# A change to a kernel

A Trainium2 kernel in Tile for eight cores. Each change is traced through the code before it is run; then its result is given, and at the end why.

## The inputs

From the reference program:

~~~python
kernel_name = 'mk_macaron_d1_jaxref_r4_24a286'
~~~

The reference program's inputs, by name, type and shape, before any split over the cores:

~~~text
L0_attn_x: bfloat16 [2, 2048, 256]
L0_attn_Wq: bfloat16 [256, 256]
L0_attn_bq: bfloat16 [256]
L0_attn_Wk: bfloat16 [256, 256]
L0_attn_bk: bfloat16 [256]
L0_attn_Wv: bfloat16 [256, 256]
L0_attn_bv: bfloat16 [256]
L0_attn_Wo: bfloat16 [256, 256]
L0_attn_bo: bfloat16 [256]
L0_ffn_gate_w: bfloat16 [16, 256]
L0_ffn_Wg: bfloat16 [16, 512, 256]
L0_ffn_Wu: bfloat16 [16, 512, 256]
L0_ffn_Wd: bfloat16 [16, 256, 512]
L0_ffn_Ws_g: bfloat16 [512, 256]
L0_ffn_Ws_u: bfloat16 [512, 256]
L0_ffn_Ws_d: bfloat16 [256, 512]
~~~

## The kernel

This version passes the check below. Parts that the changes do not touch are left out, as marked.

~~~python
import numpy as np
import ml_dtypes
import concourse.bass as bass
from concourse import mybir
from concourse.libnrt import (
    PhysicalAddress,
    get_dma_mask_from_physical,
    logical_to_physical_core_id,
)
from concourse.kernels.custom_comms.operand import DstId, remote_transfer
BF = mybir.dt.bfloat16
F32 = mybir.dt.float32
I32 = mybir.dt.int32
U32 = mybir.dt.uint32
U16 = mybir.dt.uint16
I16 = mybir.dt.int16
F16 = mybir.dt.float16
A = mybir.AluOpType
ACTF = mybir.ActivationFunctionType
AX = mybir.AxisListType
PSUM = bass.MemoryType.PSUM
P = 128
NT = 16
D = 256
FF = 512
T = 16
STEPS = (2048, 128, 8, 1, 16)
EPS = 1e-5
G4 = ("core_b", "hbm")
SAFE = 64.0
def input_shard_spec():
    return {
        "L0_attn_x": ("core_a", None, None),
        "L0_attn_Wq": (G4, None),
        "L0_attn_Wk": (G4, None),
        "L0_attn_Wv": (G4, None),
        "L0_attn_bq": (G4,),
        "L0_attn_bk": (G4,),
        "L0_ffn_Wg": (G4, None, None),
        "L0_ffn_Wu": (G4, None, None),
        "L0_ffn_Wd": (G4, None, None),
    }
def _consts():
# ... lines 44 to 50 left out
    f["iota16"] = np.tile(np.arange(16, dtype=np.float32), (P, 1))
# ... lines 52 to 97 left out
    tok = np.tile(np.arange(16)[None, :] * P + p[:, None], (1, 4))
    row, exp = np.arange(P) // 4, np.arange(P) % 4
    same = (exp[:, None] == exp[None, 0:64]).astype(np.float32)
# ... lines 101 to 104 left out
def _pack(d, np_dt):
    off, cols, c = {}, [], 0
    for k, v in d.items():
        off[k] = (c, v.shape[1])
        cols.append(v)
        c += v.shape[1]
    return off, np.concatenate(cols, 1).astype(np_dt), c
NODE = 128
NOSYNC = mybir.DependencyInfo(mybir.DependencyClass.NoSync, mybir.DependencyReason.SCHED_ONLY)
SYNC = mybir.DependencyInfo(mybir.DependencyClass.Sync, mybir.DependencyReason.DATA)
def _phys(lg, node_id):
    return logical_to_physical_core_id(lg, node_id, trn_type="TRN2")
def exchange(tc, sends, outs, expect, after=(), to=None):
# ... lines 118 to 120 left out
    ) as cc:
        same = [_phys(l, 0) for l in range(NODE)] == [_phys(l, 1) for l in range(NODE)]
        for arm in tc.SwitchCoreId([mybir.EngineType.Pool], n=NODE if same else 4 * NODE):
# ... lines 124 to 127 left out
            for i, piece in enumerate(sends(me)):
# ... lines 129 to 147 left out
                if trs:
                    sent = cc.remote_dma_fused(trs)
                    for d in after:
                        tc.add_manual_dep(sent.ins, d.name, SYNC, reason="sends what these accumulate")
# ... lines 152 to 159 left out
def kernel(tc, ins, outs):
    nc = tc.nc
    V, S, G, PE, SP = nc.vector, nc.scalar, nc.gpsimd, nc.tensor, nc.sync
# ... lines 163 to 179 left out
    with es:
        cst = es.enter_context(tc.tile_pool(name="cst", bufs=1))
        pers = es.enter_context(tc.tile_pool(name="pers", bufs=1))
        x_sb = pers.tile([P, NT, D], BF, name="x_sb", tag="rec")
        xv = x.rearrange("(j p) d -> p j d", p=P)
        idb = cst.tile([P, P], BF, name="idb")
        SP.dma_start(out=idb[:], in_=idram[:])
        g_sb = cst.tile([16, D], BF, name="g_sb")
# ... lines 188 to 192 left out
        cb = cst.tile([P, bn], BF, name="cb")
        cf = cst.tile([P, fn], F32, name="cf")
        x_own = pers.tile([P, 4, D], BF, name="x_own")
# ... lines 196 to 199 left out
        ch = cst.tile([P, hn], F16, name="ch")
        def F(k):
            o, n = foff[k]
            return cf[:, o : o + n]
        def B(k):
            o, n = boff[k]
            return cb[:, o : o + n]
        def H(k):
            o, n = hoff[k]
            return ch[:, o : o + n]
        ident = idb[:]
        iox = cst.tile([P, 2, 16, 32], I16, name="iox")
        thr16 = cst.tile([P, len(STEPS), T, 4], I16, name="thr16")
        mhalf = cst.tile([P, 4], F32, name="mhalf")
        G.memset(mhalf[:], -0.5)
        ones = cst.tile([P, P], BF, name="ones")
        V.memset(ones[:], 1.0)
        zero512 = cst.tile([P, 512], BF, name="zero512")
        V.memset(zero512[:], 0.0)
        rank_read = cst.tile([P, 1], BF, name="rank_read")
        V.tensor_copy(out=rank_read[:], in_=ones[:, bass.ds(own_v, 1)])
        wT = es.enter_context(tc.tile_pool(name="wT", bufs=1))
        sm = es.enter_context(tc.tile_pool(name="sm", bufs=2))
        work = es.enter_context(tc.tile_pool(name="work", bufs=2))
        wes = contextlib.ExitStack()
        wst = wes.enter_context(tc.tile_pool(name="wst", bufs=2))
        for o_, i_ in ((cf, fdram), (ch, hdram), (cb, bdram)):
            SP.dma_start(out=o_[:], in_=i_[:])
        def load(eng, out, in_):
            d = eng.dma_start(out=out, in_=in_)
            tc.add_manual_dep(d.ins, xload.name, SYNC, reason="the token rows come first")
        wgT = wT.tile([P, 4, 2, FF], BF, name="wgT")
        wuT = wT.tile([P, 4, 2, FF], BF, name="wuT")
        wdT = wT.tile([P, 4, 4, D], BF, name="wdT")
        wsgT = wT.tile([P, 2, FF], BF, name="wsgT")
        wsuT = wT.tile([P, 2, FF], BF, name="wsuT")
        wsdT = wT.tile([P, 4, D], BF, name="wsdT")
        def load_t(out, in_):
            d = SP.dma_start_transpose(out=out, in_=in_)
            tc.add_manual_dep(d.ins, xload.name, SYNC, reason="the token rows come first")
# ... lines 240 to 246 left out
        tab = [nc.dram_tensor(f"tab{i}", [2048, 264], U16) for i in range(2)]
        accd = [nc.dram_tensor(f"accd{i}", [2048, D], BF) for i in range(2)]
        zero = cst.tile([P, D], BF, name="zero")
        G.memset(zero[:], 0.0)
        wqkT = wT.tile([P, 2, 2, P], BF, name="wqkT")
        wvT = wT.tile([P, 2, 64], BF, name="wvT")
        woT = wT.tile([P, 4, D + 32], BF, name="woT")
        bqk_pad = wT.tile([P, 2], F32, name="bqk_pad")
        btot = wT.tile([1, D + 32], BF, name="btot")
        gT = wT.tile([P, 2, 16], BF, name="gT")
        gTf = wT.tile([P, 2, 16], F32, name="gTf")
        gs = wT.tile([P, 16], F32, name="gs")
        def chain(after, inst):
            if after is not None:
                tc.add_manual_dep(inst.ins, after.name, NOSYNC, reason="the engine takes the work in this order")
            return inst.ins
        def ln_stats(src, n):
            st = sm.tile([P, n, 6], F32, name=f"st{n}")
            mv = sm.tile([P, n, 2], F32, name=f"mv{n}")
            sd = sm.tile([P, n], F32, name=f"sd{n}")
            r = sm.tile([P, n], F32, name=f"rstd{n}")
            q = 4 if n == NT else 2
            for j in range(n):
                V.bn_stats(out=st[:, j], in_=src[:, j])
                stats_done = V.bn_aggr(out=mv[:, j], in_=st[:, j]).ins
                if j % q == q - 1:
                    c = slice(j + 1 - q, j + 1)
                    i_ = G.tensor_scalar(out=sd[:, c], in0=mv[:, c, 1], scalar1=EPS, scalar2=None, op0=A.add)
                    if j >= q:
                        tc.add_manual_dep(i_.ins, powed.name, NOSYNC, reason="one after the other")
                    powed = G.tensor_tensor(out=r[:, c], in0=sd[:, c], in1=mhalf[:, 0:q], op=A.pow).ins
            return mv, r, stats_done, powed
        def neg_mean(mv, r, n, after):
            nm = sm.tile([P, n], F32, name=f"nm{n}")
            chain(after, V.scalar_tensor_tensor(out=nm[:], in0=mv[:, :, 0], scalar=-1.0, in1=r[:], op0=A.mult, op1=A.mult))
            return nm
        def warm(ps, n, after, **kw):
            t = ps.tile([P, 3, 512] if kw["tag"] == "S" else [P, 1, 512], F32, name="warm", **kw)[:, 0]
            for _ in range(n):
                after = chain(after, PE.matmul(t, ones[:], zero512[:], start=True, stop=True, skip_group_check=True))
            return after
        def transpose_w2(ps, src, dst, eng, after=None):
            t = ps.tile([P, 2, FF], BF, tag="tr", bufs=2, name="trt")
            for kd in range(2):
                for f in range(4):
                    after = chain(after, PE.transpose(t[:, kd, f * P : f * P + P], src[:, f, kd * P : kd * P + P], ident))
            eng(dst, t[:])
            return after
        def transpose_wd(ps, src, dst, eng, after=None):
            t = ps.tile([P, 4, D], BF, tag="tr", bufs=2, name="trt")
            for f in range(4):
                for kd in range(2):
                    after = chain(after, PE.transpose(t[:, f, kd * P : kd * P + P], src[:, kd, f * P : f * P + P], ident))
            eng(dst, t[:])
            return after
        def softmax16(lg, raw, mean, g_sum, rs, n):
# ... lines 303 to 305 left out
            mx = sm.tile([P, n], F32, name=f"mx{n}")
            V.tensor_reduce(out=mx[:], in_=lg, axis=AX.X, op=A.max)
            V.tensor_tensor(out=lg, in0=lg, in1=bc(mx[:]), op=A.subtract)
            scaled = V.tensor_tensor(out=lg, in0=lg, in1=bc(rs), op=A.mult).ins
            S.activation(out=lg, in_=lg, func=ACTF.Exp)
            sm_ = sm.tile([P, n], F32, name=f"sum{n}")
            V.tensor_reduce(out=sm_[:], in_=lg, axis=AX.X, op=A.add)
            V.reciprocal(out=sm_[:], in_=sm_[:])
            return sm_, scaled
        def topk(ps, sc, between):
            TH = lambda step: thr16[:, STEPS.index(step)]
            small = lambda name, dt=I16: sm.tile([P, NT, 4], dt, name=name)
            nbc = lambda n: n.unsqueeze(1).to_broadcast([P, NT, 4])
            key = small("key")
            V.tensor_scalar(out=key[:], in0=sc, scalar1=32768.0, scalar2=32767.0, op0=A.mult, op1=A.min)
            mm = None
            def count(k, hi, hstep, lo, lstep, TL, mm):
                ch = work.tile([P, NT, T, 4], BF, name="ch")
                cl = work.tile([P, NT, TL, 4], BF, name=f"cl{TL}")
                at_ = ps.tile([64, TL, 4], F32, tag="e", bufs=2, name="at_")
                v = None
                for j0, j1 in ((0, 10), (10, NT)):
                    v = chain(v, V.tensor_tensor(
                        out=ch[:, j0:j1], in0=hi[:, j0:j1].unsqueeze(2).to_broadcast([P, j1 - j0, T, 4]),
                        in1=TH(hstep).unsqueeze(1).to_broadcast([P, j1 - j0, T, 4]), op=A.is_ge,
                    ))
                    if j0 == 0 and callable(lo):
                        lo, v = lo(v)
                for j0, j1 in ((0, 10), (10, NT)):
                    v = chain(v, V.tensor_tensor(
                        out=cl[:, j0:j1], in0=lo[:, j0:j1].unsqueeze(2).to_broadcast([P, j1 - j0, TL, 4]),
                        in1=TH(lstep)[:, 0:TL].unsqueeze(1).to_broadcast([P, j1 - j0, TL, 4]), op=A.is_ge,
                    ))
                    for j in range(j0, j1):
                        mm = chain(mm, PE.matmul(
                            at_[:].rearrange("p t e -> p (t e)"), ch[:, j].rearrange("p t e -> p (t e)"),
                            cl[:, j].rearrange("p t e -> p (t e)"), start=(j == 0), stop=(j == NT - 1),
                        ))
                ats = sm.tile([64, TL, 4], F16, name=f"ats{TL}")
# ... lines 345 to 347 left out
                cnt = ps.tile([64, TL, 4], F32, tag="e", bufs=2, name="cnt")
                mm = chain(mm, PE.matmul(cnt[:], H("here")[0:64], ats[:], start=True, stop=False))
                mm = chain(mm, PE.matmul(
                    cnt[:], H("above")[0:64], ats[:, 0:1].to_broadcast([64, TL, 4]), start=False, stop=True
                ))
                ind = sm.tile([64, TL, 4], F16, name=f"ind{TL}")
                tot = sm.tile([64, 1], F16, name="tot")
# ... lines 355 to 358 left out
                n = ps.tile([P, 4], F32, tag="e", bufs=2, name="n")
                mm = chain(mm, PE.matmul(n[:], tot[:].to_broadcast([64, P]), H("exp")[0:64], start=True, stop=True))
                return n[:], between(k, mm, v)
            nib = small("nib")
# ... lines 363 to 368 left out
            cut = small("cut")
            V.tensor_scalar(out=cut[:], in0=off[:], scalar1=128.0, scalar2=127.0, op0=A.add, op1=A.min)
            def low(step, src, dst):
                def f(v):
                    return dst, chain(v, V.tensor_scalar(out=dst[:], in0=src[:], scalar1=step, scalar2=None, op0=A.bitwise_and))
                return f
# ... lines 375 to 378 left out
            key = small("key")
            V.tensor_scalar(out=key[:], in0=fine[:], scalar1=255.0, scalar2=0.0, op0=A.min, op1=A.max)
            n, mm = count(2, key, 16, low(15, key, small("nib")), 1, 16, mm)
            kv = key[:].rearrange("p j e -> p e j")
            M = sm.tile([P, 4, 2, NT], BF, name="M")
            for i, op in enumerate((A.is_gt, A.is_equal)):
                V.scalar_tensor_tensor(
                    out=M[:, :, i], in0=kv, scalar=1.0, in1=n.unsqueeze(2).to_broadcast([P, 4, NT]), op0=A.add, op1=op
                )
            mf = M[:].rearrange("p e c j -> p (e c j)")
            run = sm.tile([P, P], BF, name="run")
            V.tensor_tensor_scan(out=run[:], data0=F("half"), data1=mf, initial=0.0, op0=A.mult, op1=A.add)
            cs = ps.tile([P, P], F32, tag="e", bufs=2, name="cs")
            PE.matmul(cs[:], B("trim1"), mf, start=True, stop=False)
            mm = PE.matmul(cs[:], ones[:], run[:], start=False, stop=True).ins
            rank = sm.tile([P, 4, 2, NT], F32, name="rank")
            V.tensor_tensor(out=rank[:].rearrange("p e c j -> p (e c j)"), in0=cs[:], in1=mf, op=A.mult)
            pos = sm.tile([P, 4, NT], I16, name="pos")
            V.scalar_tensor_tensor(out=pos[:], in0=rank[:, :, 0], scalar=-1.0, in1=rank[:, :, 1], op0=A.add, op1=A.add)
            return pos, mm
        def route(ps, pos, e0):
            pf = pos[:, e0 : e0 + 2].rearrange("p e j -> p (e j)")
            dig = sm.tile([P, 2, 32], I16, name="dig")
            for i, m in enumerate((-16, 15)):
                V.tensor_scalar(out=dig[:, i], in0=pf, scalar1=m, scalar2=None, op0=A.bitwise_and)
            hot = work.tile([P, 2, 16, 32], F16, name="hot", bufs=2)
# ... lines 405 to 408 left out
            Bl = work.tile([P, 16, 32], F16, name="Bl", bufs=2)
# ... lines 410 to 412 left out
            t16 = ps.tile([16, 2, 16], F32, tag="e", bufs=2, name="t16")
            for e in range(2):
                for j in range(NT):
                    c = 16 * e + j
                    PE.matmul(t16[:, e], hot[:, 0, :, c], Bl[:, :, c], start=(j == 0), stop=(j == NT - 1))
            t16s = sm.tile([16, 32], F16, name="t16s")
            V.tensor_copy(out=t16s[:], in_=t16[:].rearrange("p a b -> p (a b)"))
            sp = ps.tile([P, 2, 32], F32, tag="e", bufs=2, name="sp")
            for k in range(2):
                spread = PE.matmul(sp[:, k], H("spread")[0:16, k * P : k * P + P], t16s[:], start=True, stop=True)
            pr = sm.tile([P, 4, 16], F32, name="pr")
            V.tensor_tensor(
# ... lines 425 to 427 left out
            idx = sm.tile([P, 2, 2], I32, name="idx", bufs=4)
            with nc.allow_low_precision("a sum with one nonzero term"):
                last = V.tensor_reduce(out=idx[:].rearrange("p k e -> p (k e)"), in_=pr[:], axis=AX.X, op=A.add)
            return idx, last.ins, spread.ins
        def ffn(ps, stage, sc, xs, xo, base, done, between=None, idle=None, nwarm=0):
            def glu_half(xT, wg, wu, n, h, f0, after):
                step = 512 // n
                gp = ps.tile([P, step, n], F32, tag="g", bufs=2, name="gp")
                up = ps.tile([P, step, n], F32, tag="u", bufs=2, name="up")
# ... lines 437 to 442 left out
                ga = work.tile([P, step, n], BF, name="ga", bufs=3)
# ... lines 444 to 446 left out
            hs = work.tile([P, 4, 512], BF, name="hs", bufs=1)
            half = []
            def shared_piece(i, after):
                f0 = i // 2
                if i % 2 == 0:
                    half[:] = [
                        ps.tile([P, 512], F32, tag="g", bufs=2, name="gp"), ps.tile([P, 512], F32, tag="u", bufs=2, name="up")
                    ]
                for kd in range(2):
                    after = chain(after, PE.matmul(
                        half[i % 2][:], (wsgT, wsuT)[i % 2][:, kd, f0 * P : f0 * P + P], xs[:, kd], start=(kd == 0), stop=(kd == 1),
                    ))
                if i % 2:
                    ga = work.tile([P, 2, 256], BF, name="ga", bufs=3)
                    gv = ga[:].rearrange("p a b -> p (a b)")
                    S.activation(out=gv, in_=half[0][:], func=ACTF.Gelu)
                    late.append((f0, gv, half[1]))
                return after
            late = []
            def shared_mult(after):
                while late:
                    f0, gv, up = late.pop()
                    chain(after, V.scalar_tensor_tensor(out=hs[:, f0], in0=gv, scalar=0.5, in1=up[:], op0=A.mult, op1=A.mult))
            if between is None:
                def between(k, after, compared):
                    shared_mult(compared)
                    for i in (2 * k, 2 * k + 1):
                        after = shared_piece(i, after)
                    return warm(ps, 2, after, tag="tr", bufs=2)
# ... lines 476 to 481 left out
            for e0 in (0, 2):
                idx, routed, PE_last = route(ps, pos, e0)
                idxs += [idx[:, :, 0:1], idx[:, :, 1:2]]
                for e in range(2):
                    for k in range(2):
                        t = work.tile([P, 264], U16, name="xg", bufs=8)
# ... lines 488 to 492 left out
            if xs is None:
                xs, mm = xo(sorted_)
                for i in range(6):
                    mm = shared_piece(i, mm)
                    shared_mult(None)
            else:
                mm = warm(ps, 10, PE_last, tag="g", bufs=2)
            def rows(e, mm, dv):
                tp = ps.tile([P, 2, 256], BF, tag="tr", bufs=2, name="tp")
                for kd in range(2):
                    for k in range(2):
                        mm = chain(
                            mm, PE.transpose(tp[:, kd, k * P : k * P + P], xg[2 * e + k][:, kd * P : kd * P + P].bitcast(BF), ident)
                        )
                xgT = work.tile([P, 2, 256], BF, name="xgT")
                return mm, chain(dv, V.tensor_copy(out=xgT[:], in_=tp[:])), xgT
            scat = []
            def down(e, h, mm):
                o = [ps.tile([P, D], F32, tag="e", bufs=2, name="eop") for _ in range(2)]
# ... lines 512 to 514 left out
                for k in range(2):
                    w = xg[2 * e + k][:, 256:264].bitcast(F32)[:, e : e + 1]
                    eo = work.tile([P, D], BF, name="eo", bufs=4)
# ... lines 518 to 524 left out
                    for o_ in scat[2 * e - 2 : 2 * e] if e else []:
                        tc.add_manual_dep(sd, o_.name, SYNC, reason="accumulates after the previous expert")
# ... lines 527 to 529 left out
            for e in range(4):
                h = work.tile([P, 4, 256], BF, name="he", bufs=2)
# ... lines 532 to 541 left out
                elif e < 3:
                    tc.add_manual_dep(dv2, dv.name, NOSYNC, reason="the next rows are ready sooner")
# ... lines 544 to 546 left out
            acc = pers.tile([P, 4, D], F32, name="acc")
            for a2 in range(2):
                o = ps.tile([P, 2, D], F32, tag="e", bufs=2, name="so")
                for a in range(2):
                    for f in range(4):
                        last = PE.matmul(
                            o[:, a], hs[:, f, (2 * a2 + a) * P : (2 * a2 + a + 1) * P], wsdT[:, f],
                            start=(f == 0), stop=(f == 3),
                        ).ins
                V.tensor_tensor(out=acc[:, 2 * a2 : 2 * a2 + 2], in0=o[:], in1=base[:, 2 * a2 : 2 * a2 + 2], op=A.add)
            last = idle(last) or last
            if nwarm:
                warm(ps, nwarm, last, tag="g", bufs=2)
            rec = pers.tile([P, 2, 4, 2, D], BF, name="rec", tag="rec")
            def sends(me):
                b0 = me - me % 4
                return [
                    [
                        (
                            b0 + w, rec[:, a2, me % 4],
                            accd[stage][512 * w + 256 * a2 : 512 * w + 256 * a2 + 256, :].rearrange("(a p) d -> p a d", p=P), 4,
                        )
                        for w in range(4)
                    ]
                    for a2 in range(2)
                ]
            exchange(tc, sends, [rec[:, 0], rec[:, 1]], 16, scat[-2:])
            for a2 in range(2):
                o = ps.tile([P, 2, D], F32, tag="e", bufs=2, name="rs")
                for s in range(4):
                    last = PE.matmul(
                        o[:].rearrange("p a d -> p (a d)"), ident,
                        rec[:, a2, s].rearrange("p a d -> p (a d)"),
                        start=(s == 0), stop=(s == 3),
                    ).ins
                done(a2, o[:], acc[:, 2 * a2 : 2 * a2 + 2])
                summed.append(last)
        with tc.tile_pool(name="ps1", bufs=1, space=PSUM) as ps, tc.tile_pool(name="f1", bufs=1) as f1:
            warm(ps, 7, None, tag="g", bufs=2)
            g0 = ps.tile([P, 2, 16], BF, tag="tr", bufs=2, name="g0")
# ... lines 587 to 590 left out
            g1 = ps.tile([P, 16], F32, tag="e", bufs=2, name="g1")
# ... lines 592 to 594 left out
            raw = ps.tile([P, NT, 16], F32, tag="e", bufs=2, name="raw")
            for q in range(4):
                t = ps.tile([P, 2, 512], BF, tag="tr", bufs=2, name="xt")
# ... lines 598 to 600 left out
                xT = work.tile([P, 2, 512], BF, name="xT")
# ... lines 602 to 606 left out
            warm(ps, 24, lastraw, tag="g", bufs=2)
            mv, rs, _, pow16 = ln_stats(x_sb, NT)
            i_ = chain(pow16, G.tensor_copy(out=thr16[:].rearrange("p k t e -> p (k t e)"), in_=F("thr")))
            lg = f1.tile([P, NT, 16], F32, name="lg")
            sc1 = f1.tile([P, NT, 4], F32, name="sc1")
            ssum, scaled = softmax16(lg[:], raw[:], mv[:, :, 0], gs[:], rs[:], NT)
            V.tensor_tensor(
                out=sc1[:], in0=lg[:, :, bass.ds(own_v * 4, 4)], in1=ssum[:].unsqueeze(2).to_broadcast([P, NT, 4]), op=A.mult
            )
            nm = neg_mean(mv, rs, NT, scaled)
            tabs = work.tile([P, NT, 264], U16, name="tabs", tag="st", bufs=1)
            G.tensor_copy(out=tabs[:, :, 256:264].bitcast(F32), in_=sc1[:])
            for j in range(NT):
                o_ = tabs[:, j, 0:256].bitcast(BF)
                tabbed = G.tensor_scalar(
# ... lines 622 to 624 left out
            for i in range(2):
                SP.dma_start(
                    out=accd[i][:].rearrange("(p j) d -> p j d", p=P), in_=zero[:].unsqueeze(1).to_broadcast([P, NT, D])
                )
            wq_sb = wst.tile([64, 3, D], BF, name="wq_sb", bufs=1)
            for i, n in enumerate(("Wq", "Wk", "Wv")):
                SP.dma_start(out=wq_sb[:, i], in_=ins["L0_attn_" + n][:])
            bqk = wst.tile([64, 2], BF, name="bqk", bufs=1)
            SP.dma_start(out=bqk[:, 0:1], in_=ins["L0_attn_bq"][:].unsqueeze(1))
            SP.dma_start(out=bqk[:, 1:2], in_=ins["L0_attn_bk"][:].unsqueeze(1))
            bias = wst.tile([P, 4], BF, name="bias", bufs=1)
            SP.dma_start(out=bias[:, 0:2], in_=ins["L0_attn_bv"][:].rearrange("(k p) -> p k", p=P))
            SP.dma_start(out=bias[:, 2:4], in_=ins["L0_attn_bo"][:].rearrange("(k p) -> p k", p=P))
            bo_sb = wst.tile([1, D], BF, name="bo_sb", bufs=1)
            SP.dma_start(out=bo_sb[:], in_=ins["L0_attn_bo"][:].unsqueeze(0))
            wo_nat = wst.tile([P, 2, D], BF, name="wo_nat", bufs=1)
            SP.dma_start(out=wo_nat[:], in_=ins["L0_attn_Wo"][:].rearrange("(k p) i -> p k i", p=P))
            xno = f1.tile([P, 4, D], U16, name="xno")
# ... lines 643 to 645 left out
            xnoT = f1.tile([P, 2, 512], BF, name="xnoT")
            def between(k, after, compared):
                return warm(ps, 5, after, tag="tr", bufs=2)
            def xno_late(after):
                t = ps.tile([P, 2, 512], BF, tag="tr", bufs=2, name="xt")
                for kd in range(2):
                    for a in range(4):
                        after = chain(after, PE.transpose(t[:, kd, a * P : a * P + P], xno[:, a, kd * P : kd * P + P].bitcast(BF), ident))
                S.copy(out=xnoT[:], in_=t[:])
                return xnoT[:], warm(ps, 4, after, tag="tr", bufs=2)
            def attention_weights(last):
                last = warm(ps, 4, last, tag="g", bufs=2)
                for i in range(2):
                    t = ps.tile([P, 2, P], F32, tag="e", bufs=2, name="wqp")
                    for kd in range(2):
                        PE.matmul(t[:, kd], wq_sb[:, i, kd * P : kd * P + P], B("permq")[0:64], start=True, stop=True)
                    S.copy(out=wqkT[:, i], in_=t[:])
                t = ps.tile([P, 2, 64], F32, tag="e", bufs=2, name="wvp")
                for kd in range(2):
                    PE.matmul(t[:, kd], wq_sb[:, 2, kd * P : kd * P + P], ident[0:64, 0:64], start=True, stop=True)
                S.copy(out=wvT[:], in_=t[:])
                t = ps.tile([P, 2], F32, tag="e", bufs=2, name="bqp")
                PE.matmul(t[:], B("permq")[0:64], bqk[:], start=True, stop=True)
                V.tensor_copy(out=bqk_pad[:], in_=t[:])
                wop = wst.tile([P, 2, 16, 32], BF, name="wop", bufs=1)
                V.memset(wop[:], 0.0)
                V.tensor_copy(out=wop[:, :, :, 0:16], in_=wo_nat[:].rearrange("p k (h i) -> p k h i", i=16))
                for s in range(4):
                    t = ps.tile([P, D], BF, tag="tr", bufs=2, name="wot")
# ... lines 675 to 677 left out
                t = ps.tile([P, 4, 16], F32, tag="e", bufs=2, name="wogp")
# ... lines 679 to 685 left out
                wg_nat = ps.tile([P, 2, 16], F32, tag="e", bufs=2, name="wg_nat")
                for ki in range(2):
                    for ko in range(2):
                        last = PE.matmul(
                            wg_nat[:, ki], wo_nat[:, ko, ki * P : ki * P + P], gT[:, ko], start=(ko == 0), stop=(ko == 1)
                        ).ins
                biasf = wst.tile([P, 4], F32, name="biasf", bufs=1)
                S.copy(out=biasf[:], in_=bias[:])
                wgf = wst.tile([P, 2, 16], F32, name="wgf", bufs=1)
                S.copy(out=wgf[:], in_=wg_nat[:])
                warm(ps, 3, last, tag="g", bufs=2)
                wnT = wst.tile([P, 2, D], BF, name="wnT", bufs=1)
                t = ps.tile([P, 2, D], BF, tag="tr", bufs=2, name="wnt")
# ... lines 699 to 702 left out
                t = ps.tile([1, D], F32, tag="e", bufs=2, name="btp")
# ... lines 704 to 706 left out
                t = ps.tile([1, 16], F32, tag="e", bufs=2, name="btg")
                for ki in range(2):
                    PE.matmul(t[:], biasf[:, ki : ki + 1], wgf[:, ki], start=(ki == 0), stop=False)
                for ki in range(2):
                    last = PE.matmul(t[:], biasf[:, 2 + ki : 3 + ki], gTf[:, ki], start=False, stop=(ki == 1)).ins
                V.tensor_copy(out=btot[:, D : D + 16], in_=t[:])
                V.tensor_tensor(out=btot[:, D + 16 : D + 32], in0=t[:], in1=btot[:, D : D + 16], op=A.subtract)
                return last
            summed = []
            x1e = pers.tile([P, 4, D + 32], F32, name="x1e")
            x1 = x1e[:, :, 0:D]
            G.memset(x1e[:, :, D + 16 : D + 32], 0.0)
            def done1(a2, o, acc):
                V.tensor_tensor(out=x1[:, 2 * a2 : 2 * a2 + 2], in0=o, in1=acc, op=A.add)
            ffn(ps, 0, sc1[:], None, xno_late, x_own, done1, between, attention_weights, 5)
            x1T = work.tile([P, 2, 512], F32, name="x1T", tag="hs", bufs=1)
            last = warm(ps, 2, summed[-1], tag="g", bufs=2)
            x1t = [ps.tile([P, 512], F32, tag="u", bufs=2, name="x1t") for _ in range(2)]
            for a in range(4):
                for kd in range(2):
                    last = chain(last, PE.transpose(x1t[kd][:, a * P : a * P + P], x1[:, a, kd * P : kd * P + P], F("ident")))
            for kd in range(2):
                S.copy(out=x1T[:, kd], in_=x1t[kd][:])
            last = warm(ps, 7, last, tag="g", bufs=2)
            mv1, rs1, stats1, powed1 = ln_stats(x1, 4)
            xn1 = f1.tile([P, 4, D], BF, name="xn1")
# ... lines 733 to 737 left out
            xn1T = pers.tile([P, 2, 512], BF, name="xn1T")
            for a2 in range(2):
                t = ps.tile([P, 2, 256], BF, tag="tr", bufs=2, name="xt")
                for a in range(2):
                    for kd in range(2):
                        last = chain(last, PE.transpose(t[:, kd, a * P : a * P + P], xn1[:, 2 * a2 + a, kd * P : kd * P + P], ident))
                copied = S.copy(out=xn1T[:, :, 256 * a2 : 256 * a2 + 256], in_=t[:]).ins
            table = cst.tile([P, 1], F32, name="table")
            chain(copied, S.activation(out=table[:], in_=ones[:, 0:1], func=ACTF.Exp))
            t = ps.tile([P, 4, 16], F32, tag="e", bufs=2, name="x1g")
            for a in range(4):
                for kd in range(2):
                    last = chain(last, PE.matmul(t[:, a], x1T[:, kd, a * P : a * P + P], gTf[:, kd], start=(kd == 0), stop=(kd == 1)))
            S.copy(out=x1e[:, :, D : D + 16], in_=t[:])
            warm(ps, 12, last, tag="g", bufs=2)
        wes.close()
        xall = pers.tile([P, 4, 2, 512], BF, name="xall", tag="part")
# ... lines 755 to 763 left out
        recy = pers.tile([P, 4, 512], BF, name="recy")
        with tc.tile_pool(name="at", bufs=1) as at:
            ropet = work.tile([P, 2048], F32, name="ropet", tag="st", bufs=1)
            for h in range(4):
                SP.dma_start(out=ropet[32 * h : 32 * h + 32], in_=rdram[:])
            Qt = at.tile([P, 2048], BF, name="Qt")
            Kt = at.tile([P, 2048], BF, name="Kt")
            Vt = at.tile([P, NT, 4, 32], BF, name="Vt")
            V.memset(Vt[:], 1.0)
            yT = at.tile([P, 4, 512], BF, name="yT")
            def qkv_v(ps, o):
                tv = ps.tile([P, 4, 64], F32, tag="O", bufs=2, name="tv")
                for a in range(4):
                    for kd in range(2):
                        PE.matmul(tv[:, a], xall[:, o, kd, a * P : a * P + P], wvT[:, kd], start=(kd == 0), stop=(kd == 1))
                return V.tensor_copy(out=Vt[:, 4 * o : 4 * o + 4, :, 0:16], in_=tv[:].rearrange("p a (h i) -> p a h i", i=16))
            rotated = {}
            def proj(o, i, t):
                for kd in range(2):
                    PE.matmul(t, wqkT[:, i, kd], xall[:, o, kd], start=(kd == 0), stop=(kd == 1))
                tr = at.tile([P, 512], BF, name="qkr", bufs=3)
                rotated[o, i] = tr
                return V.scalar_tensor_tensor(
                    out=tr[:], in0=t, scalar=bqk_pad[:, i : i + 1], in1=ropet[:, o * 512 : o * 512 + 512], op0=A.add, op1=A.mult,
                )
            def rope(o, i, t, act=False):
                tb = slice(o * 512, o * 512 + 512)
                PE.matmul(t, B("msum"), rotated[o, i][:], start=True, stop=True)
                if i == 1:
                    return V.tensor_scalar(out=Kt[:, tb], in0=t, scalar1=F("onesb"), scalar2=None, op0=A.add)
                if act:
                    return S.copy(out=Qt[:, tb], in_=t)
                return V.tensor_copy(out=Qt[:, tb], in_=t)
            def steps(ps, o):
                spare = lambda: ps.tile([P, 512], F32, tag="O", bufs=2, name="pj1")[:]
                return [
                    lambda: proj(o, 0, spare()), lambda: rope(o, 0, spare()),
                    lambda: proj(o, 1, spare()), lambda: rope(o, 1, spare()), lambda: qkv_v(ps, o),
                ]
            def groups_of(q0, w):
                d = q0 // P
                if w == 512:
                    bk = [[(kt, h, 0, 0, 512)] for kt in range(d + 1) for h in range(4)]
                    bk += [[(d + 1, h, 0, 128, 384), (d + 3, h, 384, 384, 128)] for h in range(4)]
                    bk += [[(d + 2, h, 0, 256, 256)] for h in range(4)]
                else:
                    bk = [[(kt, h, 0, 0, 256), (kt + 1, h, 256, 0, 256)] for kt in range(0, d, 2) for h in range(4)]
                    bk += [[(d, h, 0, 0, 256), (d + 1, h, 256, 128, 128)] for h in range(4)]
                n = len(bk) - 4
                return [bk[i : min(i + 3, n)] for i in range(0, n, 3)] + [bk[n : n + 2], bk[n + 2 :]]
            CHUNKS = ((0, 512), (512, 512), (1024, 512), (1536, 256), (1792, 256))
            def attention(ps, before):
                def emit_s(q0, g):
                    t = ps.tile([P, 3, 512], F32, tag="S", bufs=2, name="St")
                    for n, bank in enumerate(g):
                        for kt, h, off, c0, w in bank:
                            PE.matmul(
                                t[:, n, off : off + w], Kt[32 * h : 32 * h + 32, kt * P : kt * P + P],
                                Qt[32 * h : 32 * h + 32, q0 + c0 : q0 + c0 + w], start=True, stop=True,
                            )
                    if len(g) == 2:
                        for _ in range(2 if q0==0 else 0):
                            PE.matmul(t[:, 2], ones[:], zero512[:], start=True, stop=True, skip_group_check=True)
                    p = at.tile([P, 3, 512], BF, name="Pt", bufs=6)
                    wd = g[0][-1][2] + g[0][-1][4]
                    S.activation(out=p[:, 0 : len(g), 0:wd], in_=t[:, 0 : len(g), 0:wd], func=ACTF.Exp, scale=0.25)
                    offs = {}
                    for n, bank in enumerate(g):
                        for kt, h, off, c0, w in bank:
                            if kt * P >= q0:
                                offs.setdefault(off, []).append(n)
                    for off, ns in offs.items():
                        v = p[:, ns[0] : ns[-1] + 1, off : off + P]
                        masked = V.tensor_tensor(
                            out=v, in0=v, in1=B("tri").unsqueeze(1).to_broadcast([P, len(ns), P]), op=A.mult
                        ).ins
                    masks.append(masked if offs else masks[-1])
                    return [(bank, p[:, n]) for n, bank in enumerate(g)]
                def norm(q0, w, O):
                    if w == 512:
                        oc = at.tile([P, w], F32, name="oc", bufs=1)
                        V.tensor_copy(out=oc[:], in_=O[:])
                        O = oc
                    dn = at.tile([P, w], F32, name=f"dn{w}", bufs=1)
                    V.stream_shuffle(dn[:], O[:, 0:w], [16 + i % 16 for i in range(32)])
                    rd = at.tile([P, w], F32, name=f"rd{w}", bufs=1)
                    for c in range(0, w, 256):
                        V.reciprocal(out=rd[:, c : c + 256], in_=dn[:, c : c + 256])
                    c = q0 % 512
                    V.tensor_tensor(out=yT[:, q0 // 512, c : c + w], in0=O[:, 0:w], in1=rd[:], op=A.mult)
                def emit_pv(q0, w_, quad, O):
                    d = q0 // P
                    final = quad[0][0][0][0] == d + 2 or (w_ == 256 and quad[0][0][0][0] == d)
                    for i in range(len(quad[0][0])):
                        for bank, p in quad:
                            kt, h, off, c0, w = bank[i]
                            pv = PE.matmul(
                                O[32 * h : 32 * h + 32, c0 : c0 + w], Vt[:, kt, h], p[:, off : off + w],
                                start=(kt == 0), stop=(final and i == len(bank) - 1), skip_group_check=True,
                            )
                    live[:] = [] if final else [(O, w_)]
                    if final:
                        norm(q0, w_, O)
                    return pv.ins
                def dummy(o, n):
                    for _ in range(n):
                        PE.matmul(o, ones[:], zero512[:, 0 : o.shape[-1]], start=False, stop=False, skip_group_check=True)
                pend = []
                live = []
                masks = [None] * 4
                def flush(keep):
                    last = None
                    while len(pend) >= 4 + keep:
                        last = emit_pv(pend[0][0], pend[0][1], [(b_, p_) for _, _, b_, p_, _ in pend[:4]], pend[0][4])
                        del pend[:4]
                    return last if not pend else None
                for c, (q0, w) in enumerate(CHUNKS):
                    O = ps.tile([P, 512], F32, tag="O", bufs=2, name="O")
                    gs_ = groups_of(q0, w)
                    for n, g in enumerate(gs_):
                        for f in before.get((c, n), ()):
                            done = f()
                            if done is not None:
                                chain(masks[-2], done)
                        pend += [(q0, w, b_, p_, O) for b_, p_ in emit_s(q0, g)]
                        flush(3 if c == 4 and n >= 8 else 7)
                        left = len(gs_) - n
                        if live and not before.get((c, n)) and c > 0 and left > 3 and n > 0:
                            dummy(live[0][0][:, 0 : live[0][1]], 2 * (512 // live[0][1]))
                last = flush(0)
                return lambda n: warm(ps, n, last, tag="S", bufs=2)
            flag = at.tile([1, 1], I32, name="flag")
            sqs = at.tile([P, 4, 2, 512], BF, name="sqs")
            guard_t = {}
            def squares(c):
                for i, t in enumerate((Qt, Kt)):
                    v = t[:, c * 512 : c * 512 + 512]
                    G.tensor_tensor(out=sqs[:, c, i], in0=v, in1=v, op=A.mult)
            def norms(ps):
                n2 = ps.tile([P, 512], F32, tag="O", bufs=2, name="n2")
                for c in range(4):
                    for i, w in enumerate(("lq", "lk")):
                        PE.matmul(n2[32 * c : 32 * c + 32], B(w), sqs[:, c, i], start=(i == 0), stop=(i == 1), skip_group_check=True)
                guard_t["m"] = at.tile([P, 1], F32, name="n2m")
                V.tensor_reduce(out=guard_t["m"][:], in_=n2[:], axis=AX.X, op=A.max)
            def guard(ps):
                nt = ps.tile([1, P], F32, tag="O", bufs=2, name="n2t")
                PE.transpose(nt[:], guard_t["m"][:], F("ident"))
                n8 = at.tile([1, 32], F32, name="n8")
                V.tensor_reduce(out=n8[:], in_=nt[:].rearrange("p (c k) -> p k c", c=4), axis=AX.X, op=A.max)
                n4 = at.tile([1, 4], F32, name="n4")
                V.tensor_tensor(out=n4[:], in0=n8[:, 0:4], in1=n8[:, 4:8], op=A.mult)
                n1 = at.tile([1, 1], F32, name="n1")
                V.tensor_reduce(out=n1[:], in_=n4[:], axis=AX.X, op=A.max)
                V.tensor_scalar(out=flag[:], in0=n1[:], scalar1=(4.0 * SAFE) ** 2, scalar2=None, op0=A.is_gt)
            def true_max():
                with tc.tile_pool(name="psm", bufs=1, space=PSUM) as ps:
                    red = at.tile([P, 64, 4], F32, name="red")
                    V.memset(red[:], -1e30)
                    for h in range(4):
                        for qt in range(NT):
                            for c in range(qt // 4 + 1):
                                n = min(4, qt + 1 - 4 * c) * P
                                t = ps.tile([P, 512], F32, tag="m", bufs=4, name="mt")
                                PE.matmul(
                                    t[:, 0:n], Qt[32 * h : 32 * h + 32, qt * P : qt * P + P],
                                    Kt[32 * h : 32 * h + 32, c * 512 : c * 512 + n], start=True, stop=True,
                                )
                                if c == qt // 4:
                                    V.scalar_tensor_tensor(
                                        out=t[:, n - P : n], in0=B("ut"), scalar=-1e30, in1=t[:, n - P : n], op0=A.mult, op1=A.add
                                    )
                                V.tensor_reduce(out=red[:, 16 * h + qt, c : c + 1], in_=t[:, 0:n], axis=AX.X, op=A.max)
                    mneg = at.tile([P, 64], F32, name="mneg")
                    V.tensor_reduce(out=mneg[:], in_=red[:], axis=AX.X, op=A.max)
                    V.tensor_scalar(out=mneg[:], in0=mneg[:], scalar1=-1.0, scalar2=None, op0=A.mult)
                    for i in range(3):
                        hb = at.tile([P, 64], BF, name="hb", bufs=1)
                        V.tensor_copy(out=hb[:], in_=mneg[:])
                        V.tensor_tensor(out=mneg[:], in0=mneg[:], in1=hb[:], op=A.subtract)
                        t = ps.tile([64, P], BF, tag="m", bufs=4, name="mtt")
                        PE.transpose(t[:], hb[:], ident)
                        hs_ = at.tile([64, P], BF, name="hs_", bufs=1)
                        V.tensor_copy(out=hs_[:], in_=t[:])
                        for h in range(4):
                            SP.dma_start(
                                out=Qt[32 * h + 16 + i : 32 * h + 17 + i, :].rearrange("o (a b) -> o a b", a=NT), in_=hs_[16 * h : 16 * h + 16, :]
                            )
            with tc.tile_pool(name="ps3", bufs=1, space=PSUM) as ps:
                t3 = [ps.tile([P, 3, 512], F32, tag="S", bufs=2, name="pj") for _ in range(2)]
                for i in (1, 0):
                    proj(0, i, t3[i][:, 0])
                busy = lambda i, n: [
                    PE.matmul(t3[i][:, 2], ones[:], zero512[:], start=True, stop=True, skip_group_check=True) for _ in range(n)
                ]
                busy(0, 2)
                keyed = rope(0, 1, t3[1][:, 1]).ins
                busy(1, 1)
                rope(0, 0, t3[0][:, 1], True)
                chain(keyed, qkv_v(ps, 0))
                s1, s2, s3 = steps(ps, 1), steps(ps, 2), steps(ps, 3)
                keep_warm = attention(
                    ps,
                    {
                        (0, 1): [lambda: chain(keyed, s1[0]()) and None],
                        (0, 2): [s1[1]],
                        (0, 3): [s1[2]],
# ... lines 971 to 989 left out
            yall = work.tile([P, 8, 4, D], BF, name="yall", tag="st", bufs=1)
            G.memset(yall[:], 0.0)
            bad = nc.values_load(flag[0:1, 0:1], min_val=0, max_val=1)
            with tc.If(bad):
                true_max()
                with tc.tile_pool(name="ps5", bufs=1, space=PSUM) as ps:
# ... lines 996 to 1002 left out
        with tc.tile_pool(name="ps4", bufs=1, space=PSUM) as ps, tc.tile_pool(name="f2", bufs=1) as f2:
            x2e = pers.tile([P, 4, D + 32], F32, name="x2e")
# ... lines 1005 to 1007 left out
            for a in range(4):
                wo.append(ps.tile([P, D + 32], F32, tag="e" if a % 2 == 0 else "u", bufs=2, name="wo"))
                PE.matmul(wo[a][:], ones[0:1, :], btot[:], start=True, stop=False)
            for a, o in enumerate(wo):
                for s in range(4):
                    last = PE.matmul(o[:], recy[:, s, a * P : a * P + P], woT[:, s], start=False, stop=(s == 3))
                V.tensor_tensor(out=x2e[:, a], in0=o[:], in1=x1e[:, a], op=A.add)
            warm(ps, 18, last.ins, tag="g", bufs=2)
            lp = f2.tile([P, 4, 16], F32, name="lp")
            V.tensor_tensor(out=lp[:], in0=x2e[:, :, D : D + 16], in1=x2e[:, :, D + 16 : D + 32], op=A.add)
            mv2, rs2, stats2, _ = ln_stats(x2, 4)
            lg2 = f2.tile([P, 4, 16], F32, name="lg2")
            ssum, scaled = softmax16(lg2[:], lp[:], mv2[:, :, 0], gs[:], rs2[:], 4)
            scs = pers.tile([P, 4, 4, 4], F32, name="scs")
# ... lines 1022 to 1025 left out
            scr = pers.tile([P, 4, 4, 4], F32, name="scr")
            xr = pers.tile([P, 4, 4, D], BF, name="xr", tag="rec")
            nm2 = neg_mean(mv2, rs2, 4, scaled)
            xn2b = pers.tile([P, 4, D], BF, name="xn2b")
            for a in range(4):
                if a < 2:
                    i_ = V.tensor_scalar(
                        out=xn2b[:, a], in0=x2[:, a], scalar1=rs2[:, a : a + 1], scalar2=nm2[:, a : a + 1], op0=A.mult, op1=A.add
                    )
                else:
                    i_ = S.activation(
                        out=xn2b[:, a], in_=x2[:, a], func=ACTF.Identity, scale=rs2[:, a : a + 1], bias=nm2[:, a : a + 1]
                    )
                tc.add_manual_dep(i_.ins, scored.name, NOSYNC, reason="the scores are sent first")
# ... lines 1040 to 1057 left out
            t = ps.tile([P, 2, 512], BF, tag="tr", bufs=2, name="xt")
            for kd in range(2):
                for a in range(4):
                    last = PE.transpose(t[:, kd, a * P : a * P + P], xn2b[:, a, kd * P : kd * P + P], ident).ins
            warm(ps, 6, last, tag="g", bufs=2)
            xn2Tb = f2.tile([P, 2, 512], BF, name="xn2Tb")
            S.copy(out=xn2Tb[:], in_=t[:])
# ... lines 1065 to 1068 left out
            yb = pers.tile([P, 4, D], BF, name="yb")
            ov = out.rearrange("(r a p) d -> p r a d", r=8, p=P)
            halves = (slice(0, 2), slice(2, 4))
            def done2(a2, o, acc):
                V.tensor_tensor(out=yb[:, halves[a2]], in0=o, in1=acc, op=A.add)
            ffn(ps, 1, sc2, xn2Tb[:], None, x2, done2, None, lambda last: None, 22)
            exchange(
                tc,
                lambda me: [
                    [(0, yall[:, me, a].rearrange("p a d -> p (a d)"), yb[:, a].rearrange("p a d -> p (a d)"), 8)] if me else []
                    for a in halves
                ],
# ... lines 1081 to 1088 left out
~~~

## The check

Each version is built for the chip and then run in the instruction-level simulator with its race detector on. The run must end, and the outputs must be finite and agree with the reference within bounds. A version can fail by a data race, a semaphore race, a deadlock, NaN or inf, wrong values, a read of memory that it has not written, or a refusal by the build. The simulator fills memory that was never written with NaN and refuses most reads of bytes that still belong to an earlier tile. Tile gives a tile its slot at its first write; tiles of one tag take their slots in the order in which the code first writes them, while other ready work may be reordered; a deadlock over slots is found when the kernel is built.

## Change 1, to the kernel above

~~~diff
--- before.py
+++ after.py
@@ -808,7 +808,15 @@
                     bk += [[(d + 2, h, 0, 256, 256)] for h in range(4)]
                 else:
                     bk = [[(kt, h, 0, 0, 256), (kt + 1, h, 256, 0, 256)] for kt in range(0, d, 2) for h in range(4)]
-                    bk += [[(d, h, 0, 0, 256), (d + 1, h, 256, 128, 128)] for h in range(4)]
+                    diag = [[(d, h, 0, 0, 256), (d + 1, h, 256, 128, 128)] for h in range(4)]
+                    if d == NT - 2:
+                        bk = diag + bk[:-4] + [
+                            [(d - 2 + i, h, 256 * (h % 2) + 128 * i, c, P) for i in range(2) for h in (g, g + 1)]
+                            for c in (0, P) for g in (0, 2)
+                        ]
+                        n = len(bk) - 4
+                        return [bk[0:2], bk[2:4]] + [bk[i : i + 3] for i in range(4, n, 3)] + [bk[n : n + 2], bk[n + 2 :]]
+                    bk += diag
                 n = len(bk) - 4
                 return [bk[i : min(i + 3, n)] for i in range(0, n, 3)] + [bk[n : n + 2], bk[n + 2 :]]
             CHUNKS = ((0, 512), (512, 512), (1024, 512), (1536, 256), (1792, 256))
@@ -825,7 +833,7 @@
                         for _ in range(2 if q0==0 else 0):
                             PE.matmul(t[:, 2], ones[:], zero512[:], start=True, stop=True, skip_group_check=True)
                     p = at.tile([P, 3, 512], BF, name="Pt", bufs=6)
-                    wd = g[0][-1][2] + g[0][-1][4]
+                    wd = max(b[2] + b[4] for b in g[0])
                     S.activation(out=p[:, 0 : len(g), 0:wd], in_=t[:, 0 : len(g), 0:wd], func=ACTF.Exp, scale=0.25)
                     offs = {}
                     for n, bank in enumerate(g):
@@ -848,21 +856,26 @@
                     V.stream_shuffle(dn[:], O[:, 0:w], [16 + i % 16 for i in range(32)])
                     rd = at.tile([P, w], F32, name=f"rd{w}", bufs=1)
                     for c in range(0, w, 256):
-                        V.reciprocal(out=rd[:, c : c + 256], in_=dn[:, c : c + 256])
+                        V.reciprocal(out=rd[:, c : min(w, c + 256)], in_=dn[:, c : min(w, c + 256)])
                     c = q0 % 512
                     V.tensor_tensor(out=yT[:, q0 // 512, c : c + w], in0=O[:, 0:w], in1=rd[:], op=A.mult)
                 def emit_pv(q0, w_, quad, O):
                     d = q0 // P
-                    final = quad[0][0][0][0] == d + 2 or (w_ == 256 and quad[0][0][0][0] == d)
+                    kt0, c0 = quad[0][0][0][0], quad[0][0][0][3]
+                    half = len(quad) == 2
+                    final = (kt0 == d + 2 or (w_ == 256 and kt0 == d)) if d < NT - 2 else half and c0 > 0
+                    first = 0 if d < NT - 2 else d
                     for i in range(len(quad[0][0])):
                         for bank, p in quad:
                             kt, h, off, c0, w = bank[i]
                             pv = PE.matmul(
                                 O[32 * h : 32 * h + 32, c0 : c0 + w], Vt[:, kt, h], p[:, off : off + w],
-                                start=(kt == 0), stop=(final and i == len(bank) - 1), skip_group_check=True,
+                                start=(kt == first), stop=(final and i == len(bank) - 1), skip_group_check=True,
                             )
-                    live[:] = [] if final else [(O, w_)]
-                    if final:
+                    live[:] = [] if final or half else [(O, w_)]
+                    if half:
+                        norm(q0 + c0, P, O[:, c0 : c0 + P])
+                    elif final:
                         norm(q0, w_, O)
                     return pv.ins
                 def dummy(o, n):
@@ -873,21 +886,22 @@
                 masks = [None] * 4
                 def flush(keep):
                     last = None
-                    while len(pend) >= 4 + keep:
-                        last = emit_pv(pend[0][0], pend[0][1], [(b_, p_) for _, _, b_, p_, _ in pend[:4]], pend[0][4])
-                        del pend[:4]
+                    while len(pend) >= 4 + keep or (pend and len(pend[0][2]) == 4 and len(pend) >= 2 + keep):
+                        n = 2 if len(pend[0][2]) == 4 else 4
+                        last = emit_pv(pend[0][0], pend[0][1], [(b_, p_) for _, _, b_, p_, _ in pend[:n]], pend[0][4])
+                        del pend[:n]
                     return last if not pend else None
                 for c, (q0, w) in enumerate(CHUNKS):
                     O = ps.tile([P, 512], F32, tag="O", bufs=2, name="O")
                     gs_ = groups_of(q0, w)
                     for n, g in enumerate(gs_):
+                        left = len(gs_) - n
                         for f in before.get((c, n), ()):
                             done = f()
                             if done is not None:
                                 chain(masks[-2], done)
                         pend += [(q0, w, b_, p_, O) for b_, p_ in emit_s(q0, g)]
                         flush(3 if c == 4 and n >= 8 else 7)
-                        left = len(gs_) - n
                         if live and not before.get((c, n)) and c > 0 and left > 3 and n > 0:
                             dummy(live[0][0][:, 0 : live[0][1]], 2 * (512 // live[0][1]))
                 last = flush(0)
~~~

### Trace

1. The diff, hunk by hunk.
 - `groups_of`: for d = 14 the diagonal banks go first and the kt 12/13 banks are rebuilt as four banks of four 128-wide pieces. It touches the St banks (tag "S") and the p offsets.
 - `emit_s`: `wd` becomes a maximum over the bank.
 - `norm`: the reciprocal range is clipped to w. New widths of 128 give the tags dn128 and rd128.
 - `emit_pv`: `start` now keys on `first`; adds `half`, a new `final`, and a per-half `norm` on a slice of O.
 - `flush`: takes pairs for four-piece banks.
 - `left` moves up.

2. `groups_of(1792, 256)`: d = 14. The ordinary list has 7 × 4 = 28 banks for kt 0 to 12. `bk[:-4]` keeps 24 (kt 0 to 11), diag adds 4 in front and the new ones 4 behind, 32 in all. Groups are [0:2], [2:4], eight of three from 4 to 27, then [28:30] and [30:32]: 12 groups. The old split was ten plus two, also 12. For c = 0, g = 0 the bank is (12,0,off 0), (12,1,off 256), (13,0,off 128), (13,1,off 384). Each is 128 wide, so 512 fp32 columns are covered once. Coverage closes: every head gets both keys for both query halves.

3. Is `wd` right? Diagonal bank: 256 and 256+128 give 384, as before. Ordinary: 512. New bank: pieces end at 128, 384, 256, 512, so 512; its last piece also ends at 512. The Exp reads only written columns, and `emit_pv` reads p up to the same end. Chunk 0 banks are 512 or 256 wide and unchanged. This closes.

4. Masks: `kt * P >= q0` holds only for kt 14 and 15, thus for groups 0 and 1, at off 0 and 256 over banks 0 and 1. Later groups append `masks[-1]`, and `masks[-2]` exists from the initial four entries. Key tiles 12 and 13 lie wholly below query 1792 and need no mask.

5. Accumulation in O of chunk 4: `first` = 14. The first quad writes (14,h) at columns 0 to 255 with start=True in quadrant h, then (15,h) at 128 to 255 with start False. Later kt 0 to 13 pieces accumulate. In the old order start was at kt 0. For d < 14, `first` is 0 and `final` is the old expression. Does a later start clear an earlier sum? kt 14 occurs once per head, each head in its own quadrant, so no.

6. `flush` by hand. Banks per chunk are 12, 28, 44, 28, all multiples of 4, so quads never straddle chunks. 112 banks end chunk 3 with pend 8. Chunk 4: n=0 gives 10; n=1 gives 12, then 8; n=2 gives 11, then 7; n=3 gives 10; n=4 gives 13, then 9; n=5 gives 12, then 8; n=6 gives 11, then 7; n=7 gives 10; n=8 with keep 3 gives 13, 9, 5; n=9 gives 8, then 4; n=10 gives 6; n=11 gives 8, then 4, which stays since 4 < 5. `flush(0)` takes two pairs, first c0 = 0, then c0 = 128. `last` is returned with pend empty.

7. Could the six Pt slots run out? At chunk 4 n=0, pend 8 spans groups of 2, 2, 3 and one piece of a 3, four slots; the new one is the fifth. At n=1 five are held and the sixth is taken; then the flush frees two. At n=2 four are held. Never seven, so no slot cycle appears.

8. O slots: O of chunk 3 finishes at n=2, as in the old order (old pend 8: 11→7, 10, 13→9). The first write to O of chunk 4 moves from n=3 to n=4. Most of the `before` entries are left out. O of chunk 3 is normalised before either point, so the printed lines show no third live holder from this move.

9. Half norm: the first pair has `half` True and `final` False and calls `norm(1792, 128, O[:, 0:128])`; the second has c0 = 128 and `norm(1920, 128, O[:, 128:256])`. The inner loop rebinds c0 to the same value. yT columns are 256:384 and 384:512 of block 3, each written once. The reciprocal covers 0:128. dn128 and rd128 add 1 KiB per partition. VectorE reads one half of O's 256 used columns while the next pair writes the other half; those are two engines on one bank, and same-bank accesses of two engines within a tensor are serialised. `live` is emptied on a half, so no dummy follows.

10. The TensorE writes of the new St banks remain. The matmul is `PE.matmul(t[:, n, off : off + w], Kt[32 * h : 32 * h + 32, ...], Qt[32 * h : 32 * h + 32, ...], start=True, stop=True)`. Contraction is 32 rows starting at partition 32h, so the row tile is h, and the output spans 128 partitions, all four quadrants. Old banks held one h only. Different heads went to different n, thus different banks. In the new bank of step 2, consecutive matmuls on the queue are h=0, 1, 0, 1 into one bank. Is there anything that orders them?

11. The Trainium skill's TensorE page says matmuls in different row groups run concurrently in the array, starting about 4 ns apart; queue order fixes start and completion order, not exclusive use of the bank. Its PSUM page says different row tiles may not access one PSUM bank at the same time and that software must synchronise them; two such writes to one bank × quadrant raise the collision at four or more columns. Here each is 128 columns. Disjoint columns do not help, since the rule is by bank. Between two TensorE instructions Tile gives queue order only, which does not cover row tiles. No semaphore or other engine stands between these matmuls. `emit_s` places them back to back, in groups 10 and 11, two banks each.

12. Are other places of that kind safe? `emit_pv` uses full 128-row contraction with column tiles 32h in O, distinct quadrants, which may share a bank. Its c0 loop repeats a quadrant only in the same row extent. So the conflict is confined to the St banks.

13. Weighing: the arithmetic, flush counts, slots and halves close. The row-tile conflict in the four rebuilt banks follows from the issue order on every run. The expected failure is a PSUM bank conflict between matmuls of heads g and g+1; the doubt left is whether the simulator's detector models row tiles.

Verdict before the run: it fails with a data race (chance of passing: 20 in 100).

### Result

The version failed with a data race.

~~~text
concourse.bass_interp.WorkerRaceCondition: Worker process crashed during simulation: 1 (exit code 1), 2 (exit code 1), 3 (exit code 1), 4 (exit code 1), 5 (exit code 1), 6 (exit code 1), 7 (exit code 1), 8 (exit code 1)
Worker 1 raised bass_rust.PsumBankConflict: PSUM bank conflict (core 0): PE WRITE(St_3549) and the earlier PE WRITE(St_3549) both use PSUM bank 3, partitions 0-31, and nothing orders them: the earlier instruction is PE instruction #2055 and engine PE is only synchronized with PE instructions through #1985. PSUM collision: two Tensor Engine matmuls from different row tiles (stationary operands at SBUF partitions 0 and 32, tiling mode 32x128) write the same PSUM bank quadrant (partitions 0-127 and 0-127) without ordering. The PE array runs different row tiles of one tiling mode concurrently; on  [cut]
Prior Instruction I-3550 :  PE Matmult out=[dt.float32@St_3549_set:[[1536, 128], [1, 128]]] in=[dt.bfloat16@Qt_2723_set+1792:[[2048, 32], [1, 128]], dt.bfloat16@Kt_2724_set+1536:[[2048, 32], [1, 128]]] start_tensor_calc=True stop_tensor_calc=True tile_size=(32, 128) tile_position=(0, 0) ldweights=False  layer=timed_kernel
Current Instruction I-3551 :  PE Matmult out=[dt.float32@St_3549_set+256:[[1536, 128], [1, 128]]] in=[dt.bfloat16@Qt_2723_set+67328:[[2048, 32], [1, 128]], dt.bfloat16@Kt_2724_set+67072:[[2048, 32], [1, 128]]] start_tensor_calc=True stop_tensor_calc=True tile_size=(32, 128) tile_position=(32, 0) ldweights=False  layer=timed_kernel
Prior Instruction Traceback:
File "kernel.py", line 979, in kernel
keep_warm = attention(
File "kernel.py", line 903, in attention
pend += [(q0, w, b_, p_, O) for b_, p_ in emit_s(q0, g)]
File "kernel.py", line 828, in emit_s
PE.matmul(
Current Instruction Traceback:
File
~~~

## Trying a fix

Steps 10 and 11 found this fault. The message's two PE writes to `St_3549`, at offsets 0 and 256, are its pieces for h=0 and h=1, from row tiles at SBUF partitions 0 and 32, in PSUM bank 3. A repair needs one head per bank, with both query halves inside it and flushed in fours.

~~~diff
--- before.py
+++ after.py
@@ -812,6 +812,6 @@
                     if d == NT - 2:
                         bk = diag + bk[:-4] + [
-                            [(d - 2 + i, h, 256 * (h % 2) + 128 * i, c, P) for i in range(2) for h in (g, g + 1)]
-                            for c in (0, P) for g in (0, 2)
+                            [(d - 2 + i, h, 2 * c + 128 * i, c, P) for c in (0, P) for i in range(2)]
+                            for h in range(4)
                         ]
                         n = len(bk) - 4
@@ -862,7 +862,7 @@
                 def emit_pv(q0, w_, quad, O):
                     d = q0 // P
-                    kt0, c0 = quad[0][0][0][0], quad[0][0][0][3]
-                    half = len(quad) == 2
-                    final = (kt0 == d + 2 or (w_ == 256 and kt0 == d)) if d < NT - 2 else half and c0 > 0
+                    kt0 = quad[0][0][0][0]
+                    half = len(quad[0][0]) == 4
+                    final = (kt0 == d + 2 or (w_ == 256 and kt0 == d)) if d < NT - 2 else half
                     first = 0 if d < NT - 2 else d
                     for i in range(len(quad[0][0])):
@@ -871,10 +871,10 @@
                             pv = PE.matmul(
                                 O[32 * h : 32 * h + 32, c0 : c0 + w], Vt[:, kt, h], p[:, off : off + w],
-                                start=(kt == first), stop=(final and i == len(bank) - 1), skip_group_check=True,
+                                start=(kt == first), stop=(final and i in (1, len(bank) - 1)), skip_group_check=True,
                             )
-                    live[:] = [] if final or half else [(O, w_)]
-                    if half:
-                        norm(q0 + c0, P, O[:, c0 : c0 + P])
-                    elif final:
+                        if half and i % 2 == 1:
+                            norm(q0 + c0, P, O[:, c0 : c0 + P])
+                    live[:] = [] if final else [(O, w_)]
+                    if final and not half:
                         norm(q0, w_, O)
                     return pv.ins
@@ -887,8 +887,7 @@
                 def flush(keep):
                     last = None
-                    while len(pend) >= 4 + keep or (pend and len(pend[0][2]) == 4 and len(pend) >= 2 + keep):
-                        n = 2 if len(pend[0][2]) == 4 else 4
-                        last = emit_pv(pend[0][0], pend[0][1], [(b_, p_) for _, _, b_, p_, _ in pend[:n]], pend[0][4])
-                        del pend[:n]
+                    while len(pend) >= 4 + keep:
+                        last = emit_pv(pend[0][0], pend[0][1], [(b_, p_) for _, _, b_, p_, _ in pend[:4]], pend[0][4])
+                        del pend[:4]
                     return last if not pend else None
                 for c, (q0, w) in enumerate(CHUNKS):
~~~

Each rebuilt bank now takes one row tile, and its offsets 0, 128, 256 and 384 cover 512 columns once. The group count stays 12; the last flush takes one whole quad and normalises columns 0 to 127, then 128 to 255. The risks are a read of O between its halves, which Tile should order by bank, the extra `stop`, the small dn128 and rd128 tiles, and the left-out `before` entries. Passing is likely. Chance of passing: 85 in 100.

The patched version passed the check.

The pass confirms that one head per bank removes the conflict; the patched version was not run on a chip. The patch cures the fault. "with both query halves inside it and flushed in fours" is this patch's choice, not a need. Nor is one head per bank the only repair: the need is that no two row tiles of one tiling mode write one bank quadrant unordered, and one head per bank meets it. Given up is the separate first-half pair: its sums needed no Exp after group 10's, while now those of heads 2 and 3, and so the first half's norm, need group 11's too. No run tested the extra `stop` alone.

## Why change 1 failed

The deciding rule stands in the message and in the Trainium skill's PSUM page: matmuls of different row tiles of one tiling mode may not write one bank quadrant unordered. Before the change each St bank held pieces of one head, so of one row tile, and queue order was enough. A chip would be harmed: the skill measured error 1004 at four or more columns per matmul, and these have 128.

The trace in hindsight. The forecast was right. Steps 10 and 11 decided it, and they hold. Step 13's doubt whether "the simulator's detector models row tiles" is settled by the message.

Step 9's rule holds: Tile serialises same-bank accesses of two engines within a tensor, so the half norm's VectorE reads of O and the next half's TensorE writes do not collide.

Step 8 rested partly on left-out `before` entries. The diagonal-first accumulation of chunk 4 and the half norms of steps 5 and 9 survive in the patched version; the pairs of step 6 do not.

To carry over. When matmuls with operands of fewer than 128 rows are packed into a shared PSUM bank, check that all pieces of one tiling mode that write one quadrant of the bank come from one row tile, or that a wait or an explicit drain orders those from different row tiles; disjoint columns and queue order do not separate different row tiles of one tiling mode.
